# Latent grouped attention, layer norms and a two-expert routed feed-forward block

A Trainium2 kernel in raw Bass, and a series of changes to it. Each change is traced through the code, then its result is given.

Five engine programs run side by side, and only semaphores order them; `Item.n` turns an item number and a step within it into a threshold, and `in_fours` runs a prologue, a loop that takes four items a turn and an epilogue. The first pass walks the batch in slots of one head: the tensor engine projects, scores, transposes and multiplies, the scalar engine takes exponentials, the vector engine takes maxima, and the two share the copies out of PSUM. Scores alternate between two `SC` banks, projections between two `PA` banks, all transposed probabilities pass through the one bank `PT`, and `probs` and `probsT` have four slots. Later stages of the same pass, one or more items behind, do the layer norms and the routing, and the pool sends token rows into per-expert queues. A second pass runs the expert layers block by block and scatters their results; a third combines and normalises them.

## The inputs

The reference program's inputs, by name, type and shape:

~~~text
L0_attn_x: float32 [32, 256, 128]
L0_attn_wq: float32 [128, 1024]
L0_attn_wk_down: float32 [128, 64]
L0_attn_wv_down: float32 [128, 64]
L0_attn_wk_up: float32 [32, 128]
L0_attn_wv_up: float32 [32, 128]
L0_attn_wo: float32 [1024, 128]
L0_ffn_g1: float32 [128]
L0_ffn_be1: float32 [128]
L0_ffn_mix_w: float32 [128, 128]
L0_ffn_mix_b: float32 [128]
L0_ffn_g2: float32 [128]
L0_ffn_be2: float32 [128]
L0_ffn_router_w: float32 [128, 8]
L0_ffn_w1: float32 [8, 128, 512]
L0_ffn_b1: float32 [8, 512]
L0_ffn_w2: float32 [8, 512, 128]
L0_ffn_b2: float32 [8, 128]
~~~

## The kernel

This version passes the check below. Parts that the changes do not touch are left out, as marked.

~~~python
from contextlib import ExitStack
import concourse.bass as bass
from concourse import mybir
F32 = mybir.dt.float32
I32 = mybir.dt.int32
U32 = mybir.dt.uint32
F32R = mybir.dt.float32r
BF16 = mybir.dt.bfloat16
ALU = mybir.AluOpType
ACT = mybir.ActivationFunctionType
AX = mybir.AxisListType
P = 128
EPS = 1e-5
MASKED = -1e30
NOWHERE = 1e6
HEADS = 8
GROUPS = 2
REP = HEADS // GROUPS
LAT = 32
EXPERTS = 8
BLOCK = 2 * P
ROW = 132
ACT_HEADS = (0, 2, 4, 6)
PROJECT_SLOTS = (0, 2, 3, 4, 5, 6, 7)
class Item:
    def __init__(self, group, off, count, size=4):
        self.group, self.off, self.count, self.size = group, off, count, size
        self.parity, self.slot = off % 2, off % 4
    def shift(self, d):
        return Item(self.group, self.off + d, self.count, self.size)
    def pair_shift(self, d):
        return Item(self.group, self.off // 2 + d, self.count // 2, self.size // 2)
    def exists(self):
        return not isinstance(self.group, int) or 0 <= self.size * self.group + self.off < self.count
    def n(self, per, k=0):
        return self.group * (self.size * per) + (self.off * per + k) if per else k
    def uses(self, per=16, ring=2):
        return self.group * (self.size // ring * per) + (self.off // ring + 1) * per
def wait(eng, sem, value):
    if not isinstance(value, int) or value > 0:
        eng.wait_ge(sem, value)
def wait_apart(eng, sem, value, apart):
    if not isinstance(value, int) or value > 0:
        eng.wait_ge(sem, value)
        eng.sem_inc(apart)
def in_fours(eng, count, step, before=1, after=1, first=1):
    for i in range(-before, 4 * first):
        step(Item(0, i, count))
    with eng.Fori(first, count // 4 - 1) as j:
        for off in range(4):
            step(Item(j, off, count))
    for i in range(count - 4, count + after):
        step(Item(0, i, count))
def build(nc, x, wq, wk_down, wv_down, wk_up, wv_up, wo, g1, be1, mix_w, mix_b, g2, be2, router_w, w1, b1, w2, b2, out):
    NB, T, D = x.shape
    F = w1.shape[2]
    FT = F // P
    QT = T // P
    assert D == P and QT == 2 and NB % 4 == 0 and FT == 4
    TILES = NB * QT
    SCALE = float(P) ** -0.5
    HB = HEADS
    x_t = x.rearrange("b (t p) d -> b p t d", p=P)
    out_t = out.rearrange("b (t p) d -> b p t d", p=P)
    TOKENS = NB * T
    REGION = TOKENS + BLOCK
    BLOCKS = 2 * TOKENS // BLOCK + EXPERTS
    SPARE = EXPERTS * REGION
    assert BLOCKS % 4 == 0
    queue_d = nc.dram_tensor("queue_scratch", [SPARE + EXPERTS * BLOCK, ROW], F32).ap()
    y_d = nc.dram_tensor("y_scratch", [2 * TOKENS, D], F32).ap()
    y_t = y_d.rearrange("(k b t p) d -> b p k t d", k=2, b=NB, p=P)
    with ExitStack() as ctx:
        stay, attention = ctx.enter_context(ExitStack()), ExitStack()
        def sb(name, shape, dt=F32, part=None):
            return (part or stay).enter_context(nc.sbuf_tensor(name, shape, dt))
        def sem(name):
            return ctx.enter_context(nc.semaphore(name))
        bank = [ctx.enter_context(nc.psum_tensor(f"bank{i}", [P, 512], F32)) for i in range(8)]
        SC, PT, YL, PA, PC = bank[0:2], bank[2], bank[3], bank[4:6], bank[6:8]
# ... lines 81 to 152 left out
        RT = 2 * QT
# ... lines 154 to 213 left out
        S = {n: sem(n) for n in names}
# ... lines 215 to 232 left out
        NA = len(ACT_HEADS)
        ND = HEADS - NA
        S1 = 7
        A_PE, A_ACT, A_DVE, A_POOL = 3, 2, 7, 9
        B_PE, B_ACT, B_DVE, B_POOL = 3, 2, 9, 4
        R_DVE = 30
        QUEUED = 16 * 2 * RT
        PLAN = 15
        SET_DVE = 17
        CONSTS = 19
        LAG = dict(after=6, first=2)
        def copied(eng, b, h):
            if h in ACT_HEADS:
                wait(eng, pt_act, b.n(NA, sum(k <= h for k in ACT_HEADS)))
            else:
                wait(eng, pt_dve, b.n(ND, sum(k <= h and k not in ACT_HEADS for k in range(HEADS))))
        def lag(b, h, d):
            return b.shift((h - d) // HEADS), (h - d) % HEADS
        block = ctx.enter_context(nc.Block())
        @block.sync
        def _(sp):
# ... lines 254 to 268 left out
            def step(i):
                c, p = i.shift(1), i.shift(1).parity
                if c.exists():
                    wait(sp, s1_pe, c.n(S1, 1 - 2 * S1))
                    sp.dma_start(xq[:, p], x_t[dyn(c)]).then_inc(xq_in[p], 16)
                c, p = i, i.parity
                if c.exists():
                    wait(sp, a_dve, c.n(A_DVE, 3 - 2 * A_DVE))
                    sp.dma_start(xr[:, p], x_t[dyn(c)]).then_inc(xr_in[p], 16)
            def dyn(c):
                return c.n(1)
# ... lines 280 to 293 left out
            def step(i):
                c, p = i, i.slot
                if c.exists():
                    row = sp.value_load(rows_i[0:1, bass.ds(c.n(1), 1)], min_val=0, max_val=SPARE + (EXPERTS - 1) * BLOCK)
                    wait_apart(sp, t_done, c.n(1, -3), S["apart_sp"])
                    wait_apart(sp, dest_done, c.n(2, -6), S["apart_sp"])
                    sp.dma_start(xb[:, p], queue_d[bass.ds(row, BLOCK), :].rearrange("(m p) d -> p m d", p=P)
                                 ).then_inc(xb_in[p], 16)
# ... lines 302 to 304 left out
            def step(i):
                c, p = i.shift(2), i.shift(2).parity
                if c.exists():
                    wait(sp, fin_dve, c.n(8, 4 - 16))
                    for k in range(2):
                        sp.dma_start(yv[:, p, k], y_t[dyn(c)][:, k]).then_inc(yv_in[p], 16)
                c, p = i.shift(-1), i.shift(-1).parity
                if c.exists():
                    wait(sp, fin_act, c.n(2, 2))
                    sp.dma_start(out_t[dyn(c)], o_sb[:, p]).then_inc(o_out[p], 16)
# ... lines 315 to 318 left out
        def _(pool):
            def const(ins):
                ins.then_inc(const_ready, 1)
            def ramp(t, pattern, start=0, by_row=0):
                const(pool.iota(t, pattern=pattern, base=start, channel_multiplier=by_row,
                                allow_small_or_imprecise_dtypes=True))
            const(pool.memset(ident[:], 0.0))
            const(pool.memset(mask_bf[:], 0.0))
            const(pool.memset(half_neg[:], -0.5))
            ramp(iota_down[:], [[-1, EXPERTS]], start=EXPERTS)
            const(pool.memset(earlier[:], 1.0))
            const(pool.memset(ones_bf[:], 1.0))
            const(pool.memset(pad_rows[:], 0.0))
            const(pool.memset(keep[:], 1.0))
            const(pool.memset(ones8[:], 1.0))
            ramp(region[:], [[REGION, EXPERTS]])
            ramp(steps_of[:], [[BLOCK, TOKENS // BLOCK]])
            ramp(block_no[:], [[1, BLOCKS]])
            const(pool.memset(rows_all[:, :, D:], 0.0))
            pool.wait_ge(const_ready, 13)
            const(pool.affine_select(out=ident[:], in_=ident[:], compare_op=ALU.not_equal, fill=1.0,
                                     base=0, pattern=[[-1, P]], channel_multiplier=1))
            const(pool.affine_select(out=mask_bf[:], in_=mask_bf[:], compare_op=ALU.is_ge, fill=MASKED,
                                     base=0, pattern=[[-1, P]], channel_multiplier=1))
            const(pool.affine_select(out=earlier[:], in_=earlier[:], compare_op=ALU.is_ge, fill=0.0,
                                     base=-1, pattern=[[1, P]], channel_multiplier=-1))
            const(pool.memset(pad_rows[:, :, D:D + 1], NOWHERE))
            ramp(rows_all[:, :, D], [[P, TILES]], by_row=1)
            pool.wait_ge(const_ready, 18)
            pool.tensor_copy(ident_bf[:], ident[:]).then_inc(const_ready, 1)
            def wait(eng, sem, value):
                wait_apart(eng, sem, value, S["apart_pool"])
            def fetch(q):
                if not q.exists():
                    return
                wait(pool, r_dve, q.n(R_DVE, R_DVE))
                wait(pool, b_pool, q.n(2 * B_POOL, 2 * B_POOL))
                if isinstance(q.group, int):
                    pool.sem_inc(r_pool)
                    return
                wait(pool, queued[q.parity], q.uses(QUEUED) - QUEUED)
                pool.tensor_copy(stage[:, q.parity], rows_all[:, bass.ds(q.n(RT), RT), :]).then_inc(r_pool, 1)
                wait(pool, r_pool, q.n(1, 1))
            def enqueue(q, which):
                if not q.exists():
                    return
                for n in which:
                    k, t = divmod(n, RT)
                    row = rows_all[:, q.n(RT, t), :] if isinstance(q.group, int) else stage[:, q.parity, t, :]
                    pool.indirect_dma_start(
                        out=queue_d, out_offset=bass.IndirectOffsetOnAxis(ap=slots[:, q.parity, k, t:t + 1], axis=0),
                        in_=row, in_offset=None, bounds_check=SPARE - 1, oob_is_err=False,
                    ).then_inc(queued[q.parity], 16)
            def step(i):
                even = i.parity == 0
                q = i.pair_shift(-3)
                if even:
                    fetch(q)
                c = i.shift(-2)
                if c.exists():
                    wait(pool, b_dve, c.n(B_DVE, 6))
                    pool.tensor_scalar(ve2[:], mv2[:, :, 1], EPS, None, ALU.add, ALU.bypass).then_inc(b_pool, 1)
                    wait(pool, b_pool, c.n(B_POOL, 1))
                    pool.tensor_tensor(r2[:], ve2[:], half_neg[:], ALU.pow).then_inc(b_pool, 1)
                    pool.tensor_tensor(x12[:, bass.ds(c.n(QT), QT), :], x1[:], x2[:], ALU.add).then_inc(b_pool, 1)
                    wait(pool, b_dve, c.n(B_DVE, 8))
                    pool.tensor_copy(rows_all[:, bass.ds(c.n(QT), QT), 0:D], z2[:]).then_inc(b_pool, 1)
                enqueue(q, range(0, 3) if even else range(6, 8))
                c = i.shift(-1)
                if c.exists():
                    wait(pool, a_dve, c.n(A_DVE, 7))
                    pool.tensor_scalar(ve1[:], mv1[:, :, 1], EPS, None, ALU.add, ALU.bypass).then_inc(a_pool, 1)
                    wait(pool, a_pool, c.n(A_POOL, 1))
                    pool.tensor_tensor(r1[:], ve1[:], half_neg[:], ALU.pow).then_inc(a_pool, 1)
                    wait(pool, b_pool, c.n(B_POOL))
                    pool.tensor_tensor(x1[:], a_sb[:], mv1[:, :, 0].unsqueeze(2).broadcast_to([P, QT, D]),
                                       ALU.subtract).then_inc(a_pool, 1)
                    wait(pool, a_pool, c.n(A_POOL, 3))
                    pool.tensor_tensor(x1[:], x1[:], r1[:].unsqueeze(2).broadcast_to([P, QT, D]),
                                       ALU.mult).then_inc(a_pool, 1)
                    wait(pool, a_pool, c.n(A_POOL, 4))
                    pool.tensor_tensor(x1c[:], x1[:], c1[:].unsqueeze(1).broadcast_to([P, QT, D]),
                                       ALU.add).then_inc(a_pool, 1)
                    pool.tensor_tensor(u1[:, 0], mv1[:, :, 1], r1[:], ALU.mult).then_inc(a_pool, 1)
                    wait(pool, a_pool, c.n(A_POOL, 6))
                    pool.tensor_tensor(u1[:, 1], u1[:, 0], r1[:], ALU.mult).then_inc(a_pool, 1)
                    wait(pool, a_pool, c.n(A_POOL, 7))
                    pool.tensor_scalar(u1[:, 2], u1[:, 1], EPS, None, ALU.add, ALU.bypass).then_inc(a_pool, 1)
                    wait(pool, a_pool, c.n(A_POOL, 8))
                    pool.tensor_tensor(rr1[:], u1[:, 2], half_neg[:], ALU.pow).then_inc(a_pool, 1)
                if even:
                    enqueue(q, range(3, 6))
            in_fours(pool, NB, step, **LAG)
            def step(i):
                c, p = i, i.slot
                if c.exists():
                    wait(pool, y_read, c.n(1, 1))
                    wait(pool, dest_done, c.n(2, 2))
                    for m in range(2):
                        pool.indirect_dma_start(
                            out=y_d, out_offset=bass.IndirectOffsetOnAxis(ap=dest[:, p, m:m + 1], axis=0),
                            in_=yb[:, p, m, :], in_offset=None, bounds_check=2 * TOKENS - 1, oob_is_err=False,
                        ).then_inc(y_sent[p], 16)
            in_fours(pool, BLOCKS, step, before=0, after=0)
            def step(i):
                c, p = i, i.parity
                if c.exists():
                    wait(pool, fin_dve, c.n(8, 8))
                    wait(pool, fin_act, c.n(2, -2))
                    pool.tensor_scalar(ve3[:], mv3[:, p, :, 1], EPS, None, ALU.add, ALU.bypass).then_inc(fin_pool, 1)
                    wait(pool, fin_pool, c.n(4, 1))
                    pool.tensor_tensor(r3[:, p], ve3[:], half_neg[:], ALU.pow).then_inc(fin_pool, 1)
                    wait(pool, fin_pool, c.n(4, 2))
                    pool.tensor_tensor(mr3[:], mv3[:, p, :, 0], r3[:, p], ALU.mult).then_inc(fin_pool, 1)
                    wait(pool, fin_pool, c.n(4, 3))
                    pool.tensor_scalar(nb3[:, p], mr3[:], -1.0, None, ALU.mult, ALU.bypass).then_inc(fin_pool, 1)
            in_fours(pool, NB, step, before=0, after=0)
        @block.tensor
        def _(pe):
# ... lines 438 to 470 left out
            def scores(b, h):
                g, p, bk = h // REP, b.parity, SC[h % 2]
                if h == 0:
                    wait(pe, s1_dve, b.n(S1, 2))
                if h % 2 == 0:
                    wait(pe, s1_act, b.n(S1, 4 + h // 2))
                    wait(pe, s1_dve, b.n(S1, 3 + h // 2))
                wait(pe, exp_done, b.n(HB, h - 1))
                for t in range(QT):
# ... lines 480 to 484 left out
            def transpose_probs(b, h):
                wait(pe, exp_done, b.n(HB, h + 1))
                copied(pe, *lag(b, h, 1))
                for n in range(3):
                    ins = tr(PT[:, n * P:(n + 1) * P], probs[:, h % 4, n * P:(n + 1) * P], ident[:])
                ins.then_inc(pt_done, 1)
            def values(b, h):
# ... lines 492 to 494 left out
                if h == 0:
                    wait(pe, s1_dve, b.n(S1, 7))
                    wait(pe, a_dve, b.n(A_DVE, 2 - A_DVE))
                o = YL[LAT * r:LAT * (r + 1), :]
# ... lines 499 to 503 left out
            def s1(c, slot):
                if not c.exists() or slot not in PROJECT_SLOTS:
                    return
                k = PROJECT_SLOTS.index(slot)
                p, pa = c.parity, PA[(c.parity + k) % 2]
                wait(pe, s1_dve, c.n(S1, k - 1))
                if k == 0:
                    wait(pe, xq_in[p], c.uses())
                    for t in range(QT):
                        ins = tr(pa[:, t * P:(t + 1) * P], xq[:, p, t], ident[:])
                elif k == 6:
                    wait_apart(pe, s1_act, c.n(S1, 3), S["apart_pe"])
                    for t in range(QT):
                        for g in range(GROUPS):
                            o = (t * GROUPS + g) * LAT
                            ins = tr(pa[:, o:o + LAT], vT[96:128, g, t * P:(t + 1) * P], ident[96:128, 96:128])
                else:
                    hi, lo = (wkv_hi, wkv_lo) if k == 1 else (wq_hi, wq_lo)
                    rows = 4 * LAT if k == 1 else 3 * LAT
                    if k == 3:
                        wait(pe, s1_act, c.n(S1, 3))
                    wait(pe, s1_dve, c.n(S1, 1))
                    for n in range(2):
                        j = n if k == 1 else 2 * (k - 2) + n
                        o = pa[0:rows, n * T:(n + 1) * T]
                        w_hi, w_lo = (w[:, j].rearrange("p r l -> p (r l)") for w in (hi, lo))
                        mm(o, w_hi, xT_hi[:], start=True, stop=False)
                        mm(o, w_hi, xT_lo[:], start=False, stop=False)
                        ins = mm(o, w_lo, xT_hi[:], start=False, stop=True)
                ins.then_inc(s1_pe, 1)
            def after(b, slot):
                c = b.shift(-1)
                if c.exists() and slot == 1:
                    wait(pe, a_act, c.n(A_ACT, 1))
                    wait(pe, b_act, c.n(B_ACT, 1 - B_ACT))
                    for g in range(GROUPS):
                        for t in range(QT):
                            ins = tr(PC[0][:, (g * QT + t) * P:(g * QT + t + 1) * P],
                                     recb[:, t, g * REP:(g + 1) * REP].rearrange("p h l -> p (h l)"), ident[:])
                    ins.then_inc(a_pe, 1)
                if c.exists() and slot == 4:
                    wait(pe, a_dve, c.n(A_DVE, 2))
                    for t in range(QT):
                        for g in range(GROUPS):
                            ins = mm(PC[0][:, t * P:(t + 1) * P], ylT[:, g, t * P:(t + 1) * P], wvo[:, g, :],
                                     start=g == 0, stop=g == GROUPS - 1)
                    ins.then_inc(a_pe, 1)
                if c.exists() and slot == 7:
                    wait(pe, a_pool, c.n(A_POOL, 4))
                    for t in range(QT):
                        ins = tr(PC[0][:, t * P:(t + 1) * P], x1[:, t], ident[:])
                    ins.then_inc(a_pe, 1)
                c = b.shift(-2)
                if c.exists() and slot == 1:
                    wait(pe, b_dve, c.n(B_DVE))
                    wait(pe, b_act, c.n(B_ACT, 1))
                    for t in range(QT):
                        ins = mm(PC[1][:, t * P:(t + 1) * P], x1T[:, t * P:(t + 1) * P], m1[:], start=True, stop=True)
                    ins.then_inc(b_pe, 1)
                q = b.pair_shift(-2)
                if q.exists() and b.parity == 1 and slot == 3:
                    wait(pe, r_dve, q.n(R_DVE, 17))
                    wait(pe, b_dve, b.shift(-2).n(B_DVE, 2) if b.shift(-2).exists() else 0)
                    hot = both_hot[:].rearrange("p t e -> p (t e)")
                    n = RT * EXPERTS
                    mm(PC[1][:, 0:n], earlier[:], hot, start=True, stop=True)
                    mm(PC[1][:, n:2 * n], ones_bf[:], hot, start=True, stop=True).then_inc(r_pe, 1)
                if c.exists() and slot == 4:
                    wait(pe, b_dve, c.n(B_DVE, 8))
                    q = b.pair_shift(-2)
                    wait(pe, r_dve, (q.n(R_DVE, 18) if b.parity == 1 else q.n(R_DVE, 18 - R_DVE)) if q.exists() or
                         b.parity == 0 else 0)
                    for t in range(QT):
                        ins = tr(PC[1][:, t * P:(t + 1) * P], z2[:, t], ident[:])
                    ins.then_inc(b_pe, 1)
                if c.exists() and slot == 6:
                    wait(pe, b_act, c.n(B_ACT, 2))
                    for t in range(QT):
                        ins = mm(PC[1][:, t * EXPERTS:(t + 1) * EXPERTS], z2T[:, t * P:(t + 1) * P], rg[:],
                                 start=True, stop=True)
                    ins.then_inc(b_pe, 1)
            def step(b):
                for h in range(HEADS):
                    bb, hh = lag(b, h, -1)
                    if bb.exists():
                        scores(bb, hh)
                    bb, hh = lag(b, h, 4)
                    if bb.exists():
                        values(bb, hh)
                    s1(b.shift(1), h)
                    after(b, h)
                    bb, hh = lag(b, h, 2)
                    if bb.exists():
                        transpose_probs(bb, hh)
            in_fours(pe, NB, step, **LAG)
            pe.wait_ge(w_in[4], 32)
            pe.wait_ge(plan_dve, PLAN)
            def expert_of(eng, c):
                return eng.value_load(experts_i[0:1, bass.ds(c.n(1), 1)], min_val=0, max_val=EXPERTS - 1)
            def rows_to_columns(c):
                p = c.parity
                wait(pe, xb_in[c.slot], c.uses(ring=4))
                wait(pe, zt_done, c.n(1, -1))
                for m in range(2):
                    ins = tr(bank[6 + p][:, m * P:(m + 1) * P], xb[:, c.slot, m, 0:D], ident[:])
                ins.then_inc(t_done, 1)
# ... lines 610 to 631 left out
            def step(i):
                if i.shift(1).exists():
                    rows_to_columns(i.shift(1))
                if i.exists():
                    up(i)
                if i.shift(-1).exists():
                    down(i.shift(-1))
            in_fours(pe, BLOCKS, step, before=1, after=1)
        @block.scalar
        def _(act):
            cp = nc.scalar.copy
            act.wait_ge(set_pe, 1)
            cp(upT[:].rearrange("p n l -> p (n l)"), bank[0][:, 0:2 * LAT]).then_inc(set_act, 1)
            act.wait_ge(set_pe, 2)
            cp(wqT[:, 0:4].rearrange("p h k -> p (h k)"), bank[1][:])
            cp(wqT[:, 4:8].rearrange("p h k -> p (h k)"), bank[2][:]).then_inc(set_act, 1)
            act.wait_ge(set_pe, 5)
            cp(wvo[:].rearrange("p g k -> p (g k)"), bank[5][:, 0:2 * P]).then_inc(set_act, 1)
            act.wait_ge(set_dve, SET_DVE)
            def exps(b, h):
                p, bk = b.parity, SC[h % 2]
                wait(act, max_done, b.n(HB, h + 1))
                wait(act, pt_done, b.n(HB, h - 3))
                for t in range(QT):
                    ins = nc.scalar.activation(probs[:, h % 4, t * P:(t + 1 + t) * P], bk[:, t * T:t * T + (t + 1) * P],
                                               ACT.Exp, bias=negm[:, p, t, h:h + 1], accum_out=sums[:, p, t, h:h + 1])
                ins.then_inc(exp_done, 1)
            def copy_probs(b, h):
                if h in ACT_HEADS:
                    wait(act, pt_done, b.n(HB, h + 1))
                    wait(act, pv_done, b.n(HB, h - 3))
                    cp(probsT[:, h % 4, :], PT[:, 0:3 * P]).then_inc(pt_act, 1)
            def s1(c, slot):
                if not c.exists() or slot not in PROJECT_SLOTS:
                    return
                k = PROJECT_SLOTS.index(slot)
                p, pa = c.parity, PA[(c.parity + k) % 2]
                if k == 6:
                    return
                wait(act, s1_pe, c.n(S1, k + 1))
                if k == 0:
                    cp(xT_hi[:], pa[:, 0:T]).then_inc(s1_act, 1)
                elif k == 1:
                    cp(ks[0:96, p].rearrange("p g t -> p (g t)"), pa[0:96, :]).then_inc(s1_act, 1)
                else:
                    j = 2 * (k - 2)
                    cp(qs[0:96, p, j:j + 2].rearrange("p h t -> p (h t)"), pa[0:96, :]).then_inc(s1_act, 1)
            def s1_v(c, slot):
                if c.exists() and slot == PROJECT_SLOTS[1]:
                    pa = PA[(c.parity + 1) % 2]
                    cp(vT[96:128].rearrange("p g t -> p (g t)"), pa[96:128, :]).then_inc(s1_act, 1)
            def after(b, slot):
                c = b.shift(-2)
                if c.exists() and slot == 0:
                    wait(act, a_pe, c.n(A_PE, 3))
                    cp(x1T[:], PC[0][:, 0:T]).then_inc(b_act, 1)
                c = b.shift(-1)
                if c.exists() and slot == 0:
                    wait(act, a_dve, c.n(A_DVE, 1))
                    cp(recb[:], recips[:].unsqueeze(3).broadcast_to([P, QT, HEADS, LAT])).then_inc(a_act, 1)
                if c.exists() and slot == 2:
                    wait(act, a_pe, c.n(A_PE, 1))
                    cp(rs_sb[:].rearrange("p g t -> p (g t)"), PC[0][:, :]).then_inc(a_act, 1)
                c = b.shift(-2)
                if c.exists() and slot == 5:
                    wait(act, b_pe, c.n(B_PE, 2))
                    cp(z2T[:], PC[1][:, 0:T]).then_inc(b_act, 1)
                q = b.pair_shift(-2)
                if q.exists() and b.parity == 0 and slot == 2:
                    wait(act, r_dve, q.n(R_DVE, 2))
                    nc.scalar.activation(expd[:], shifted[:], ACT.Exp).then_inc(r_act, 1)
            def step(b):
                for h in range(HEADS):
                    bb, hh = lag(b, h, 1)
                    s1(bb.shift(1), hh)
                    b3, h3 = lag(b, h, 3)
                    if b3.exists():
                        copy_probs(b3, h3)
                    if b.exists():
                        exps(b, h)
                    s1_v(bb.shift(1), hh)
                    after(b, h)
            in_fours(act, NB, step, **LAG)
            def step(i):
                c, p = i.shift(1), i.shift(1).parity
                if c.exists():
                    wait(act, t_done, c.n(1, 1))
                    wait(act, up_done, c.n(2, -2))
                    cp(zT[:, p], bank[6 + p][:, 0:BLOCK]).then_inc(zt_done, 1)
                c, p = i, i.parity
                if c.exists():
                    for f in range(FT):
                        if f % 2 == 0:
                            wait(act, up_done, c.n(2, f // 2 + 1))
                        if f == 0:
                            wait(act, down_done, c.n(1, -1))
                        nc.scalar.activation(hT[:, p, f, :],
                                             bank[2 * p + f // 2][:, (f % 2) * BLOCK:(f % 2 + 1) * BLOCK],
                                             ACT.Silu, bias=w1_cur[:, p, F + f:F + f + 1]).then_inc(silu_done, 1)
            in_fours(act, BLOCKS, step, before=1, after=0)
            def step(i):
                c, p = i, i.parity
                if c.exists():
                    wait(act, fin_pool, c.n(4, 4))
                    wait(act, o_out[p], c.uses() - 16)
                    for t in range(QT):
                        nc.scalar.activation(o_sb[:, p, t], acc[:, p, t], ACT.Identity, bias=nb3[:, p, t:t + 1],
                                             scale=r3[:, p, t:t + 1]).then_inc(fin_act, 1)
            in_fours(act, NB, step, before=0, after=0)
        @block.vector
        def _(dve):
            v = nc.vector
            links = [0]
            def link(ins):
                links[0] += 1
                ins.then_inc(set_dve, 1)
                dve.wait_ge(set_dve, links[0])
# ... lines 749 to 770 left out
            v.tensor_tensor(w1_sb[:, :, F:F + FT], bank[7][:, 0:32].rearrange("p (e f) -> p e f", f=FT),
                            vecT[:, 0:32].rearrange("p (e f) -> p e f", f=FT), ALU.add)
            link(v.tensor_scalar(w1_sb[:, :, 0:F], w1_sb[:, :, 0:F], vecT[:, 34:35], None, ALU.mult))
            link(v.memset(keep[:, :, 0:1], 0.0))
            link(v.tensor_copy(base[:], region[:]))
            assert links[0] == SET_DVE, links[0]
            def maxes(b, h):
                p, bk = b.parity, SC[h % 2]
                wait(dve, sc_done, b.n(HB, h + 1))
                for t in range(QT):
                    ins = v.tensor_reduce(negm[:, p, t, h:h + 1], bk[:, t * T:t * T + (t + 1) * P], axis=AX.X,
                                          op=ALU.max, negate=True)
                ins.then_inc(max_done, 1)
            def copy_probs(b, h):
                if h not in ACT_HEADS:
                    wait(dve, pt_done, b.n(HB, h + 1))
                    wait(dve, pv_done, b.n(HB, h - 3))
                    v.tensor_copy(probsT[:, h % 4, :], PT[:, 0:3 * P]).then_inc(pt_dve, 1)
            def s1(c, slot):
                if not c.exists() or slot not in PROJECT_SLOTS:
                    return
                k = PROJECT_SLOTS.index(slot)
                p, pa = c.parity, PA[(c.parity + k) % 2]
                if k == 0:
                    wait(dve, s1_act, c.n(S1, 1))
                    ins = v.tensor_tensor(xT_lo[:], pa[:, 0:T], xT_hi[:], ALU.subtract)
                elif k == 1:
                    wait(dve, s1_act, c.n(S1, 2))
                    low = ks[64:96, p].rearrange("p g t -> p (g t)")
                    ins = v.tensor_tensor(low, pa[64:96, :], low, ALU.subtract)
                elif k == 6:
                    wait(dve, s1_pe, c.n(S1, 7))
                    ins = v.tensor_copy(v_sb[:, p].rearrange("p t g l -> p (t g l)"), pa[:, 0:QT * GROUPS * LAT])
                else:
                    wait(dve, s1_act, c.n(S1, k + 2))
                    j = 2 * (k - 2)
                    low = qs[32:64, p, j:j + 2].rearrange("p h t -> p (h t)")
                    ins = v.tensor_tensor(low, pa[32:64, :], low, ALU.subtract)
                ins.then_inc(s1_dve, 1)
            def latents(b, slot):
                c = b.shift(-1)
                if c.exists() and slot == 3:
                    wait(dve, a_act, c.n(A_ACT, 2))
                    wait(dve, pv_done, c.n(HB, HEADS))
                    v.tensor_tensor(ylT[:].rearrange("p g t -> p (g t)"), YL[:, :],
                                    rs_sb[:].rearrange("p g t -> p (g t)"), ALU.mult).then_inc(a_dve, 1)
            def stats(src, st, mv, done, value, between=lambda: None):
                between()
                wait(dve, done, value(0))
                for t in range(QT):
                    v.bn_stats(st[:, t], src[:, t]).then_inc(done, 1)
                between()
                wait_apart(dve, done, value(2), S["apart_dve"])
                for t in range(QT):
                    v.bn_aggr(mv[:, t], st[:, t]).then_inc(done, 1)
            def after(b, slot, between):
                c = b.shift(-1)
                if c.exists() and slot == 0:
                    wait(dve, exp_done, c.n(HB, HEADS))
                    v.reciprocal(recips[:], sums[:, c.parity]).then_inc(a_dve, 1)
                if c.exists() and slot == 5:
                    wait(dve, a_pe, c.n(A_PE, 2))
                    wait(dve, xr_in[c.parity], c.uses())
                    v.tensor_tensor(a_sb[:], PC[0][:, 0:T].rearrange("p (t d) -> p t d", t=QT), xr[:, c.parity],
                                    ALU.add).then_inc(a_dve, 1)
                    stats(a_sb, st1, mv1, a_dve, lambda k: c.n(A_DVE, 3 + k), between)
                c = b.shift(-2)
                if c.exists() and slot == 2:
                    wait(dve, b_pe, c.n(B_PE, 1))
                    wait(dve, a_pool, c.n(A_POOL, 9))
                    wait(dve, b_pool, c.n(B_POOL))
                    for t in range(QT):
                        v.scalar_tensor_tensor(x2[:, t], PC[1][:, t * P:(t + 1) * P], rr1[:, t:t + 1], x1c[:, t],
                                               ALU.mult, ALU.add).then_inc(b_dve, 1)
                    stats(x2, st2, mv2, b_dve, lambda k: c.n(B_DVE, 2 + k), between)
                if c.exists() and slot == 3:
                    wait(dve, b_pool, c.n(B_POOL, 2))
                    for t in range(QT):
                        v.tensor_scalar(z2[:, t], x2[:, t], mv2[:, t, 0:1], r2[:, t:t + 1],
                                        ALU.subtract, ALU.mult).then_inc(b_dve, 1)
                if c.exists() and slot == 7:
                    wait(dve, b_pe, c.n(B_PE, 3))
                    v.tensor_tensor(logits[:, c.parity],
                                    PC[1][:, 0:QT * EXPERTS].rearrange("p (t e) -> p t e", t=QT),
                                    rb[:].unsqueeze(1).broadcast_to([P, QT, EXPERTS]), ALU.add).then_inc(b_dve, 1)
            down8 = iota_down[:].unsqueeze(1).broadcast_to(small)
            def over(t):
                return t.unsqueeze(2).broadcast_to(small)
            def by_expert(t):
                return t.rearrange("p t e -> p e t")
            pair_logits = logits[:].rearrange("p b t e -> p (b t) e")
            ROUTE = [
# ... lines 863 to 896 left out
            BY_SLOT = (1, 2, 2, 4, 6, 8, 10, 12, 14, 16, 17, 17, 21, 24, 27, 30)
            def route(b, k):
# ... lines 899 to 902 left out
                if k == 0:
                    wait(dve, b_dve, b.shift(-4 - b.parity).shift(1).n(B_DVE, B_DVE))
                if k == 2:
                    wait(dve, r_act, q.n(1, 1))
# ... lines 907 to 912 left out
            def step(b):
                for h in range(HEADS):
                    at = b.parity * HEADS + h
                    left = list(range(BY_SLOT[at - 1] if at else 0, BY_SLOT[at]))
                    def between():
                        if left:
                            route(b, left.pop(0))
                    latents(b, h)
                    bb, hh = lag(b, h, 3)
                    if bb.exists():
                        copy_probs(bb, hh)
                    if len(left) > 3:
                        between()
                    bb, hh = lag(b, h, 1)
                    s1(bb.shift(1), hh)
                    between()
                    bb, hh = lag(b, h, -1)
                    if bb.exists():
                        maxes(bb, hh)
                    between()
                    after(b, h, between)
                    while left:
                        between()
            in_fours(dve, NB, step, **LAG)
            planned = [0]
            def plan(ins):
                planned[0] += 1
                ins.then_inc(plan_dve, 1)
                dve.wait_ge(plan_dve, planned[0])
            dve.wait_ge(r_dve, R_DVE * NB // 2)
            plan(v.tensor_copy(pads_i[:], base[0:1, :]))
            plan(v.scalar_tensor_tensor(amount[:], region[:], -1.0, base[:], ALU.mult, ALU.add))
            many = [P, EXPERTS, TOKENS // BLOCK]
            plan(v.tensor_tensor(filled[:], amount[:].unsqueeze(2).broadcast_to(many),
                                 steps_of[:].unsqueeze(1).broadcast_to(many), ALU.is_gt))
            plan(v.tensor_reduce(n_blocks[:], filled[:], axis=AX.X, op=ALU.add))
            plan(v.tensor_tensor_scan(ends[:], ones8[:], n_blocks[:], 0.0, ALU.mult, ALU.add))
            many = [P, BLOCKS, EXPERTS]
            plan(v.tensor_tensor(past[:], block_no[:].unsqueeze(2).broadcast_to(many),
                                 ends[:].unsqueeze(1).broadcast_to(many), ALU.is_ge))
            plan(v.tensor_tensor(past_n[:], past[:], n_blocks[:].unsqueeze(1).broadcast_to(many), ALU.mult))
            plan(v.tensor_reduce(block_expert[:], past[:], axis=AX.X, op=ALU.add))
            plan(v.tensor_reduce(block_start[:], past_n[:], axis=AX.X, op=ALU.add))
            plan(v.tensor_tensor(block_row[:], block_no[:], block_start[:], ALU.subtract))
            plan(v.tensor_scalar(block_row[:], block_row[:], float(BLOCK), None, ALU.mult))
            plan(v.scalar_tensor_tensor(block_row[:], block_expert[:], float(REGION), block_row[:], ALU.mult, ALU.add))
            plan(v.tensor_copy(rows_i[:], block_row[0:1, :]))
            plan(v.tensor_scalar(block_expert[:], block_expert[:], float(EXPERTS - 1), None, ALU.min))
# ... lines 961 to 963 left out
            def expert_of(c):
                return dve.value_load(experts_i[0:1, bass.ds(c.n(1), 1)], min_val=0, max_val=EXPERTS - 1)
            def step(i):
                c, p = i.shift(1), i.shift(1).parity
                if c.exists():
                    e = expert_of(c)
                    wait(dve, up_done, c.n(2, -2))
                    wait(dve, silu_done, c.n(FT, -FT))
                    v.tensor_copy(w1_cur[:, p], w1_sb[:, bass.ds(e, 1), :].rearrange("p e f -> p (e f)")
                                  ).then_inc(w1_moved, 1)
                c, p = i, i.slot
                if c.exists():
                    wait(dve, xb_in[p], c.uses(ring=4))
                    wait(dve, dest_done, c.n(2))
                    v.tensor_scalar(other[:], xb[:, p, :, D + 1], block_expert[:, bass.ds(c.n(1), 1)], float(TOKENS),
                                    ALU.not_equal, ALU.mult).then_inc(dest_done, 1)
                    wait(dve, dest_done, c.n(2, 1))
                    wait(dve, y_sent[p], c.uses(32, ring=4) - 32)
                    v.tensor_tensor(dest[:, p], other[:], xb[:, p, :, D], ALU.add).then_inc(dest_done, 1)
                c, p = i.shift(-1), i.shift(-1).parity
                if c.exists():
                    e = expert_of(c)
                    wait(dve, down_done, c.n(1, 1))
                    wait(dve, y_sent[c.slot], c.uses(32, ring=4) - 32)
                    v.tensor_tensor(yb[:, c.slot],
                                    bank[4 + p][:, 0:2 * D].rearrange("p (m d) -> p m d", m=2),
                                    b2_bc[:, bass.ds(e, 1), :].broadcast_to([P, 2, D]),
                                    ALU.add).then_inc(y_read, 1)
            in_fours(dve, BLOCKS, step, before=1, after=1)
            def step(i):
                c, p = i, i.parity
                if not c.exists():
                    return
                wait(dve, yv_in[p], c.uses(32))
                wait(dve, fin_act, c.n(2, -2))
                for t in range(QT):
                    tile = bass.ds(c.n(QT, t), 1)
                    v.scalar_tensor_tensor(acc1[:, t], yv[:, p, 0, t], weights[:, 0, tile],
                                           x12[:, tile, :].rearrange("p a d -> p (a d)"),
                                           ALU.mult, ALU.add).then_inc(fin_dve, 1)
                wait(dve, fin_dve, c.n(8, 2))
                for t in range(QT):
                    tile = bass.ds(c.n(QT, t), 1)
                    v.scalar_tensor_tensor(acc[:, p, t], yv[:, p, 1, t], weights[:, 1, tile], acc1[:, t],
                                           ALU.mult, ALU.add).then_inc(fin_dve, 1)
                stats(acc[:, p], st3, mv3[:, p], fin_dve, lambda k: c.n(8, 4 + k))
            in_fours(dve, NB, step, before=0, after=0)
_INS = ['L0_attn_x', 'L0_attn_wq', 'L0_attn_wk_down', 'L0_attn_wv_down', 'L0_attn_wk_up', 'L0_attn_wv_up', 'L0_attn_wo',
        'L0_ffn_g1', 'L0_ffn_be1', 'L0_ffn_mix_w', 'L0_ffn_mix_b', 'L0_ffn_g2', 'L0_ffn_be2', 'L0_ffn_router_w',
        'L0_ffn_w1', 'L0_ffn_b1', 'L0_ffn_w2', 'L0_ffn_b2']
def kernel(**inputs):
# ... lines 1015 to 1019 left out
    for name in _INS:
        a = np.ascontiguousarray(inputs[name])
        arrays[f"in_{name}"] = a
        args.append(nc.dram_tensor(f"in_{name}", a.shape, mybir.dt.from_np(a.dtype), kind="ExternalInput").ap())
    shape = inputs["L0_attn_x"].shape
    args.append(nc.dram_tensor("out_0", shape, F32, kind="ExternalOutput").ap())
# ... lines 1026 to 1029 left out
~~~

## The check

Each version is built for the chip and then run in the instruction-level simulator with its race detector on. The run must end, and the outputs must be finite and agree with the reference within bounds. A version can fail by a data race (a PSUM bank conflict among them), a semaphore race, a deadlock, NaN or inf, wrong values, a read of memory that it has not written, or a refusal by the build. The simulator fills memory that was never written with NaN and refuses most reads of bytes that still belong to an earlier tile.

## Change 1, to the kernel above

~~~diff
--- before.py
+++ after.py
@@ -20,7 +20,7 @@
 EXPERTS = 8
 BLOCK = 2 * P
 ROW = 132
-ACT_HEADS = (0, 2, 4, 6)
+ACT_HEADS = (0, 1, 3, 5, 7)
 PROJECT_SLOTS = (0, 2, 3, 4, 5, 6, 7)
 class Item:
     def __init__(self, group, off, count, size=4):
@@ -380,9 +380,13 @@
                     pool.tensor_scalar(ve2[:], mv2[:, :, 1], EPS, None, ALU.add, ALU.bypass).then_inc(b_pool, 1)
                     wait(pool, b_pool, c.n(B_POOL, 1))
                     pool.tensor_tensor(r2[:], ve2[:], half_neg[:], ALU.pow).then_inc(b_pool, 1)
+                    pool.tensor_tensor(z2[:], x2[:], mv2[:, :, 0].unsqueeze(2).broadcast_to([P, QT, D]),
+                                       ALU.subtract).then_inc(b_pool, 1)
+                    wait(pool, b_pool, c.n(B_POOL, 3))
+                    rstd = r2[:].unsqueeze(2).broadcast_to([P, QT, D])
+                    pool.tensor_tensor(rows_all[:, bass.ds(c.n(QT), QT), 0:D], z2[:], rstd, ALU.mult).then_inc(b_pool, 1)
+                    pool.tensor_tensor(z2[:], z2[:], rstd, ALU.mult).then_inc(b_pool, 1)
                     pool.tensor_tensor(x12[:, bass.ds(c.n(QT), QT), :], x1[:], x2[:], ALU.add).then_inc(b_pool, 1)
-                    wait(pool, b_dve, c.n(B_DVE, 8))
-                    pool.tensor_copy(rows_all[:, bass.ds(c.n(QT), QT), 0:D], z2[:]).then_inc(b_pool, 1)
                 enqueue(q, range(0, 3) if even else range(6, 8))
                 c = i.shift(-1)
                 if c.exists():
@@ -520,8 +524,6 @@
                 else:
                     hi, lo = (wkv_hi, wkv_lo) if k == 1 else (wq_hi, wq_lo)
                     rows = 4 * LAT if k == 1 else 3 * LAT
-                    if k == 3:
-                        wait(pe, s1_act, c.n(S1, 3))
                     wait(pe, s1_dve, c.n(S1, 1))
                     for n in range(2):
                         j = n if k == 1 else 2 * (k - 2) + n
@@ -569,7 +571,7 @@
                     mm(PC[1][:, 0:n], earlier[:], hot, start=True, stop=True)
                     mm(PC[1][:, n:2 * n], ones_bf[:], hot, start=True, stop=True).then_inc(r_pe, 1)
                 if c.exists() and slot == 4:
-                    wait(pe, b_dve, c.n(B_DVE, 8))
+                    wait(pe, b_pool, c.n(B_POOL, 5))
                     q = b.pair_shift(-2)
                     wait(pe, r_dve, (q.n(R_DVE, 18) if b.parity == 1 else q.n(R_DVE, 18 - R_DVE)) if q.exists() or
                          b.parity == 0 else 0)
@@ -673,13 +675,10 @@
                     cp(xT_hi[:], pa[:, 0:T]).then_inc(s1_act, 1)
                 elif k == 1:
                     cp(ks[0:96, p].rearrange("p g t -> p (g t)"), pa[0:96, :]).then_inc(s1_act, 1)
+                    cp(vT[96:128].rearrange("p g t -> p (g t)"), pa[96:128, :]).then_inc(s1_act, 1)
                 else:
                     j = 2 * (k - 2)
                     cp(qs[0:96, p, j:j + 2].rearrange("p h t -> p (h t)"), pa[0:96, :]).then_inc(s1_act, 1)
-            def s1_v(c, slot):
-                if c.exists() and slot == PROJECT_SLOTS[1]:
-                    pa = PA[(c.parity + 1) % 2]
-                    cp(vT[96:128].rearrange("p g t -> p (g t)"), pa[96:128, :]).then_inc(s1_act, 1)
             def after(b, slot):
                 c = b.shift(-2)
                 if c.exists() and slot == 0:
@@ -702,14 +701,13 @@
                     nc.scalar.activation(expd[:], shifted[:], ACT.Exp).then_inc(r_act, 1)
             def step(b):
                 for h in range(HEADS):
+                    bb, hh = lag(b, h, 3)
+                    if bb.exists():
+                        copy_probs(bb, hh)
                     bb, hh = lag(b, h, 1)
                     s1(bb.shift(1), hh)
-                    b3, h3 = lag(b, h, 3)
-                    if b3.exists():
-                        copy_probs(b3, h3)
                     if b.exists():
                         exps(b, h)
-                    s1_v(bb.shift(1), hh)
                     after(b, h)
             in_fours(act, NB, step, **LAG)
             def step(i):
@@ -795,7 +793,7 @@
                     wait(dve, s1_act, c.n(S1, 1))
                     ins = v.tensor_tensor(xT_lo[:], pa[:, 0:T], xT_hi[:], ALU.subtract)
                 elif k == 1:
-                    wait(dve, s1_act, c.n(S1, 2))
+                    wait(dve, s1_act, c.n(S1, 3))
                     low = ks[64:96, p].rearrange("p g t -> p (g t)")
                     ins = v.tensor_tensor(low, pa[64:96, :], low, ALU.subtract)
                 elif k == 6:
@@ -923,12 +921,12 @@
                         copy_probs(bb, hh)
                     if len(left) > 3:
                         between()
-                    bb, hh = lag(b, h, 1)
-                    s1(bb.shift(1), hh)
-                    between()
                     bb, hh = lag(b, h, -1)
                     if bb.exists():
                         maxes(bb, hh)
+                    between()
+                    bb, hh = lag(b, h, 1)
+                    s1(bb.shift(1), hh)
                     between()
                     after(b, h, between)
                     while left:
~~~

The change moves more probability copies to the scalar engine, regroups the `vT` copy, reorders vector and scalar work, and has the pool compute `z2` and fill `rows_all` itself. Two things are to be checked: whether `B_POOL` equals the number of `b_pool` increments per item, and whether every write of `z2`, the vector engine's in `after` included, is ordered against the other accesses of it.

For one item the pool now increments `b_pool` six times: `ve2`, `r2`, the `z2` subtraction, the `rows_all` product, the `z2` product and `x12`. `B_POOL` is still 4, so thresholds built with `c.n(B_POOL, k)` fit item 0 alone; for item 1, `c.n(B_POOL, 2)` is 6, which item 0 reaches by itself.

`z2` now has two writers. The pool waits for `b_dve` at `c.n(B_DVE, 6)`, and its subtraction into `z2[:]` is the third `b_pool` increment. The vector engine's `after` still writes `z2[:, t]` in slot 3, behind `wait(dve, b_pool, c.n(B_POOL, 2))`. For item 0 that value is 2, reached when `r2` completes, and it says nothing about the third instruction. The other direction is open too: the vector engine's two writes are `b_dve` 7 and 8, and the pool waits only for 6.

Item 0's writes are therefore unordered. This comes before the wrong constant acts: the pool's item 1 work waits for `a_dve` increments of slot 5, behind slot 3 on the vector queue.

Verdict: it fails with a data race.

Result: the version failed with a data race.

~~~text
RaceCondition: Single-core race (core 0)
WRITE(z2) without proper synchronization with prior op WRITE(z2) which is Pool instruction #36, but this WRITE is only synchronized with Pool instructions through #35.
Prior Instruction I-758 :  PL TensorTensor out=[dt.float32@z2_set:[[256, 128], [1, 256]]] in=[dt.float32@x2_set:[[256, 128], [1, 256]], dt.float32@mv2_set:[[4, 128], [2, 2], [0, 128]]] op=AluOpType.subtract  update:S[b_pool]++1
[cut]
~~~

## Change 2, to the kernel above

~~~diff
--- before.py
+++ after.py
@@ -520,8 +520,6 @@
                 else:
                     hi, lo = (wkv_hi, wkv_lo) if k == 1 else (wq_hi, wq_lo)
                     rows = 4 * LAT if k == 1 else 3 * LAT
-                    if k == 3:
-                        wait(pe, s1_act, c.n(S1, 3))
                     wait(pe, s1_dve, c.n(S1, 1))
                     for n in range(2):
                         j = n if k == 1 else 2 * (k - 2) + n
@@ -673,13 +671,10 @@
                     cp(xT_hi[:], pa[:, 0:T]).then_inc(s1_act, 1)
                 elif k == 1:
                     cp(ks[0:96, p].rearrange("p g t -> p (g t)"), pa[0:96, :]).then_inc(s1_act, 1)
+                    cp(vT[96:128].rearrange("p g t -> p (g t)"), pa[96:128, :]).then_inc(s1_act, 1)
                 else:
                     j = 2 * (k - 2)
                     cp(qs[0:96, p, j:j + 2].rearrange("p h t -> p (h t)"), pa[0:96, :]).then_inc(s1_act, 1)
-            def s1_v(c, slot):
-                if c.exists() and slot == PROJECT_SLOTS[1]:
-                    pa = PA[(c.parity + 1) % 2]
-                    cp(vT[96:128].rearrange("p g t -> p (g t)"), pa[96:128, :]).then_inc(s1_act, 1)
             def after(b, slot):
                 c = b.shift(-2)
                 if c.exists() and slot == 0:
@@ -704,12 +699,11 @@
                 for h in range(HEADS):
                     bb, hh = lag(b, h, 1)
                     s1(bb.shift(1), hh)
-                    b3, h3 = lag(b, h, 3)
-                    if b3.exists():
-                        copy_probs(b3, h3)
                     if b.exists():
                         exps(b, h)
-                    s1_v(bb.shift(1), hh)
+                    bb, hh = lag(b, h, 3)
+                    if bb.exists():
+                        copy_probs(bb, hh)
                     after(b, h)
             in_fours(act, NB, step, **LAG)
             def step(i):
@@ -795,7 +789,7 @@
                     wait(dve, s1_act, c.n(S1, 1))
                     ins = v.tensor_tensor(xT_lo[:], pa[:, 0:T], xT_hi[:], ALU.subtract)
                 elif k == 1:
-                    wait(dve, s1_act, c.n(S1, 2))
+                    wait(dve, s1_act, c.n(S1, 3))
                     low = ks[64:96, p].rearrange("p g t -> p (g t)")
                     ins = v.tensor_tensor(low, pa[64:96, :], low, ALU.subtract)
                 elif k == 6:
@@ -923,12 +917,12 @@
                         copy_probs(bb, hh)
                     if len(left) > 3:
                         between()
-                    bb, hh = lag(b, h, 1)
-                    s1(bb.shift(1), hh)
-                    between()
                     bb, hh = lag(b, h, -1)
                     if bb.exists():
                         maxes(bb, hh)
+                    between()
+                    bb, hh = lag(b, h, 1)
+                    s1(bb.shift(1), hh)
                     between()
                     after(b, h, between)
                     while left:
~~~

The change moves the `vT` copy into the scalar engine's `s1`, drops a tensor-engine wait, and reorders `copy_probs`, `exps`, `maxes` and `s1`. Two things are to be checked: whether the tensor engine's `k == 3` write of its `PA` bank is still ordered after the `vT` copy's read through `s1_dve`, and whether the new scalar and vector orders leave no cycle of waits.

`PA[(c.parity + k) % 2]` gives `k == 1` and `k == 3` one bank. An item's `s1_act` increments are `xT_hi` 1, `ks` 2, `vT` 3 and four `qs` copies. The vector engine's `k == 1` subtraction waits for `c.n(S1, 3)`; the Trainium skill's page "PSUM — Partial Sum Buffer" calls the scalar queue strict FIFO, so 3 is the `vT` copy. The subtraction is `s1_dve` increment 2, which `wait(pe, s1_dve, c.n(S1, k - 1))` demands at `k == 3`. The read precedes the overwrite.

Number heads and slots T across items. In slot T the scalar engine runs `s1`, `exps` of T, then `copy_probs` of T-3. `exps` needs `maxes` of T, from vector slot T-1, and transposes through T-4. The copy needs the transpose of T-3, from tensor slot T-1.

The vector engine's `maxes` of T+1 needs the scores that open tensor slot T, which need `exps` only through T-1. Its `s1` needs the scalar `s1` opening slot T, fed by tensor slot T-1. Within slot T only `transpose_probs` of T-2, the last tensor work there, needs that slot's copy. No circle closes.

Verdict: it passes the check.

Result: the version passed the check.

## Change 3, on top of change 2

~~~diff
--- before.py
+++ after.py
@@ -20,7 +20,7 @@
 EXPERTS = 8
 BLOCK = 2 * P
 ROW = 132
-ACT_HEADS = (0, 2, 4, 6)
+ACT_HEADS = (0, 2, 4, 5, 6)
 PROJECT_SLOTS = (0, 2, 3, 4, 5, 6, 7)
 class Item:
     def __init__(self, group, off, count, size=4):
~~~

The change adds head 5 to `ACT_HEADS`, so that the scalar engine rather than the vector engine copies that head's probabilities out of `PT`. Two things are to be checked: whether the thresholds in `copied` match the `pt_act` and `pt_dve` increments for every head, and whether the copies of heads 4, 5 and 6 in a row on the scalar engine leave no cycle of waits with `transpose_probs` and `exps`.

A head in `ACT_HEADS` gets one scalar-engine copy and one `pt_act` increment; any other head gets one vector-engine copy and one `pt_dve` increment. `NA` becomes 5 and `ND` 3. `copied` asks `pt_act` for 1, 2, 3, 4, 5 at heads 0, 2, 4, 5, 6 and `pt_dve` for 1, 2, 3 at heads 1, 3, 7, plus 5 or 3 for each earlier item. Each engine takes its heads in rising order, with one call a slot, so each threshold is the increment of its own head.

With the lag of 3, heads 4, 5 and 6 are copied in scalar slot 7 and in slots 0 and 1 of the next step. Each copy waits for its own transpose, and each transpose for the previous head's copy, so that chain only runs forward.

`exps` stands before the copy in a slot. Counting on from the item's head 0, in those three slots it runs heads 7, 8 and 9 and needs transposes through 3, 4 and 5. These need copies through heads 2, 3 and 4, all of slots at least two back. No `exps` waits for a copy behind it.

Verdict: it passes the check.

Result: the version passed the check.

## Change 4, to the kernel above

~~~diff
--- before.py
+++ after.py
@@ -520,8 +520,6 @@
                 else:
                     hi, lo = (wkv_hi, wkv_lo) if k == 1 else (wq_hi, wq_lo)
                     rows = 4 * LAT if k == 1 else 3 * LAT
-                    if k == 3:
-                        wait(pe, s1_act, c.n(S1, 3))
                     wait(pe, s1_dve, c.n(S1, 1))
                     for n in range(2):
                         j = n if k == 1 else 2 * (k - 2) + n
@@ -673,6 +671,7 @@
                     cp(xT_hi[:], pa[:, 0:T]).then_inc(s1_act, 1)
                 elif k == 1:
                     cp(ks[0:96, p].rearrange("p g t -> p (g t)"), pa[0:96, :]).then_inc(s1_act, 1)
+                    cp(vT[96:128].rearrange("p g t -> p (g t)"), pa[96:128, :]).then_inc(s1_act, 1)
                 else:
                     j = 2 * (k - 2)
                     cp(qs[0:96, p, j:j + 2].rearrange("p h t -> p (h t)"), pa[0:96, :]).then_inc(s1_act, 1)
~~~

The change adds a `vT` copy to the scalar engine's `s1` beside the one in `s1_v`, and removes the tensor engine's `s1_act` wait at `k == 3`. Two things are to be checked: whether every `vT` copy reads its `PA` bank before the `k == 3` projection overwrites it, and whether `s1_act` rises by exactly `S1` per item, as its waiters assume.

`PA[(c.parity + k) % 2]` is one bank for `k == 1` and `k == 3`. At `k == 3` the tensor engine now waits for `s1_dve` at `c.n(S1, 2)`, the vector engine's `k == 1` subtraction, which itself waits only for `s1_act` at `c.n(S1, 2)`, the `ks` copy. Both `vT` copies stand behind `ks`, so in item 0, which has no earlier scores to wait for, neither read of `pa[96:128, :]` is ordered before the overwrite.

An item's `s1_act` increments are `xT_hi`, `ks`, `vT`, `vT` again and four `qs` copies: 8, where `S1` is 7. In item 0 the fourth is the second `vT` copy, so the vector engine's `k == 2` wait for 4 passes without a `qs` copy.

The pair itself comes sooner. Item 0's copies run in step -1 at `h` 3, where `copy_probs` and `exps` have no existing item. The `s1` copy and the `s1_v` copy into `vT[96:128]` are thus adjacent, with no wait between them, and these two writes are unordered. They carry the same bytes, so on a chip this pair alone would do no harm; the other two faults need later slots' work.

Verdict: it fails with a data race.

Result: the version failed with a data race.

~~~text
RaceCondition: Single-core race (core 0)
WRITE(vT) without proper synchronization with prior op WRITE(vT) which is Activation instruction #7, but this WRITE is only synchronized with Activation instructions through #5.
Prior Instruction I-6178 : ACT TensorCopy out=[dt.float32@vT_set+49152:[[512, 32], [1, 512]]] in=[dt.float32@bank5_set+49152:[[512, 32], [1, 512]]]  update:S[s1_act]++1
Current Instruction I-6179 : ACT TensorCopy out=[dt.float32@vT_set+49152:[[512, 32], [1, 512]]] in=[dt.float32@bank5_set+49152:[[512, 32], [1, 512]]]  update:S[s1_act]++1
~~~
